# A change to a kernel

A Trainium2 kernel in raw Bass. Each change is traced through the code before it is run; then its result is given, and at the end why.

## The inputs

From the reference program:

~~~python
kernel_name = 'mk_recurrent_d2_jaxref_r8_05c400'
~~~

The reference program's inputs, by name, type and shape:

~~~text
L0_attn_X: float32 [4, 1024, 128]
L0_attn_W_qkv: float32 [128, 3072]
L0_attn_W_out: float32 [1024, 128]
L0_ffn_router_w: float32 [8, 128]
L0_ffn_w_fc: float32 [8, 512, 128]
L0_ffn_w_proj: float32 [8, 128, 512]
L0_ffn_shared_fc: float32 [512, 128]
L0_ffn_shared_proj: float32 [128, 512]
L1_attn_dt: float32 [64]
L1_attn_A: float32 [64]
L1_attn_Bmat: float32 [128, 64]
L1_attn_C: float32 [64, 128]
L1_attn_D: float32 [128]
L1_attn_norm_w: float32 [128]
L1_ffn_w_gate: float32 [352, 128]
L1_ffn_w_up: float32 [352, 128]
L1_ffn_w_down: float32 [128, 352]
~~~

## The kernel

This version passes the check below. Parts that the changes do not touch are left out, as marked.

~~~python
import concourse.bass as bass
from concourse import mybir
from contextlib import ExitStack
F32 = mybir.dt.float32
F32R = mybir.dt.float32r
U32 = mybir.dt.uint32
ALU = mybir.AluOpType
ACT = mybir.ActivationFunctionType
AX = mybir.AxisListType
B, T, D = 4, 1024, 128
NT = B * T
P = 128
TILES = NT // P
TPB = T // P
CH = 512
NCH = NT // CH
H, DH = 16, 64
PAIRS = H // 2
E, FF = 8, 512
NE = E + 1
FT = FF // P
S = 64
INNER = 352
IB = [(0, 128), (128, 128), (256, 96)]
BLK = 16
LN_EPS = 1e-5
# ... lines 27 to 39 stand in the diff
    logits = sb("logits", [P, TILES, E], F32)
    top = sb("top", [P, TILES, 8], F32)
    top_i = sb("top_i", [P, TILES, 8], U32)
# ... lines 43 to 48 stand in the diff
    pick2 = sb("pick2", [P, TILES, E], F32)
    comb = sb("comb", [P, TILES, NE], F32)
    comb_hl = sb("comb_hl", [P, TILES, 2 * NE], F32R)
    iota8 = sb("iota8", [P, E], F32)
    ps_t = [pb(f"ps_t{i}", [P, TPB * P]) for i in range(2)]
    ps_lg = pb("ps_lg", [P, TILES * E])
# ... lines 55 to 63 stand in the diff
    rw_done = sem("rw_done")
# ... lines 65 to 228 stand in the diff
    hi_done = sem("moe_hi_done")
    lo_done = sem("moe_lo_done")
    down_done = sem("down_done")
    cb_ready = sem("cb_ready")
# ... lines 233 to 362 stand in the diff
    KT = T // P
    STEPS = 2 * KT
    CK = 2 * STEPS
    SCALE = DH ** -0.5
    NM = 8
    K2R = DH + NM
    NPR = 8
    HALVES = 16
    PER_STEP = HALVES // KT
    EARLY = 2
    COPIED = 4 * 16
    PARTS = 4
    ADDS = 2 * (KT - 1)
    ADD0 = 8
    qkv = sb("qkv_raw", [P, PAIRS, 3, 2 * DH], F32)
    wout = sb("wout_raw", [P, PAIRS, D], F32)
    w_hi = sb("w_hi", [P, 3, 2 * DH], F32R)
    w_lo = sb("w_lo", [P, 3, 2 * DH], F32R)
    wo = [sb(f"wo{i}", [P, D], F32) for i in range(2)]
    Q1 = [[sb(f"Q1_{p}{x}", [P, T], F32R) for x in range(2)] for p in range(2)]
    Q2 = [[sb(f"Q2_{p}{x}", [K2R, T], F32R) for x in range(2)] for p in range(2)]
    K1 = [[sb(f"K1_{p}{x}", [P, T], F32R) for x in range(2)] for p in range(2)]
    K2 = [[sb(f"K2_{p}{x}", [K2R, T], F32R) for x in range(2)] for p in range(2)]
    vT = sb("vT", [P, T], F32)
# ... lines 387 to 400 left out
    w_in = sem("attn_w_in")
# ... lines 402 to 413 left out
    hi_done = sem("qk_hi_done")
# ... lines 415 to 426 left out
    LAST = ["den1", "out1"]
# ... lines 428 to 432 left out
    READ = {"a": xa_done, "v": xv_done}
# ... lines 434 to 461 left out
    with nc.Block() as block:
        @block.sync
        def _(sp):
            sp.dma_start(qkv[:, :, :, :], g.inp["qkv_d"]).then_inc(w_in, 16)
            sp.dma_start(wout[:, :, :], g.inp["wout_d"]).then_inc(w_in, 16)
            sp.dma_start(mask[DH:K2R, :, :], g.inp["mask_d"]).then_inc(w_in, 16)
            def copies(n, par):
                for name in ("K0", "K1", "Q0", "Q1"):
                    sp.wait_ge(hi_done, rounded(n, name))
                    cols = slice(int(name[1]) * CH, (int(name[1]) + 1) * CH)
                    for x in range(2):
                        if name[0] == "K":
                            sp.dma_start(K1[par][x][DH:P, cols].bitcast(F32), K1[par][x][0:DH, cols].bitcast(F32)).then_inc(k_copied, 16)
                        else:
                            sp.dma_start(Q2[par][x][0:DH, cols].bitcast(F32), Q1[par][x][0:DH, cols].bitcast(F32)).then_inc(q_copied, 16)
            copies(None, 0)
            for n, par in pairs(sp):
                copies(n, 1 - par)
            sp.wait_ge(k_copied, COPIED * (N + 1))
            sp.wait_ge(q_copied, COPIED * (N + 1))
        @block.tensor
        def _(pe):
            def other(n, par, name, b):
# ... lines 485 to 499 left out
                if name[0] in "KQ" or name in ("V0", "V1"):
                    c = "QKV".index(name[0])
                    tok = bass.ds(b * T + int(name[1]) * CH, CH)
# ... lines 503 to 535 left out
            def values(n, par, t):
                hf, kt = divmod(t, KT)
                for x in range(2):
# ... lines 539 to 541 left out
                    nc.tensor.matmul(ps_v[hf][rows, :], V[par][:, kt, rows], probs[:, k % NPR, :],
                                     start=kt == 0, stop=kt == KT - 1).then_inc(pv_done, 1)
# ... lines 544 to 584 left out
            for name in LAST:
                other(N, 0, name, 0)
        @block.scalar
        def _(act):
            def stage(n, par):
                nc.scalar.activation(wo[1 - par][:, :], wout[:, bass.ds((n + 1) % PAIRS, 1), :].rearrange("p a d -> p (a d)"), ACT.Copy)
                nc.scalar.activation(w_hi[:, :, :].rearrange("p c d -> p (c d)"),
                                     qkv[:, bass.ds((n + 2) % PAIRS, 1), :, :].rearrange("p a c d -> p (a c d)"),
                                     ACT.Copy).then_inc(w_staged, 1)
            def read(n, name, par):
                if READER[name] == "v" and name[0] not in "KQ":
                    return
                o = bank(n, name)
                act.wait_ge(x_ready, nth(n, name))
                if name[0] in "KQ":
                    cols = slice(int(name[1]) * CH, (int(name[1]) + 1) * CH)
                    for x in range(2):
                        rows = o[x * DH:(x + 1) * DH, :]
                        ins = nc.scalar.activation((K1 if name[0] == "K" else Q1)[par][x][0:DH, cols], rows, ACT.Copy)
                    ins.then_inc(hi_done, 1)
                elif name in ("V0", "V1"):
                    cols = slice(int(name[1]) * CH, (int(name[1]) + 1) * CH)
                    nc.scalar.activation(vT[:, cols], o[:, :], ACT.Copy).then_inc(xa_done, 1)
                elif name in ("VT0", "VT1"):
# ... lines 609 to 614 stand in the diff
            nc.scalar.activation(wo[0][:, :], wout[:, 0, :], ACT.Copy)
            nc.scalar.activation(wo[1][:, :], wout[:, 1, :], ACT.Copy)
            nc.scalar.activation(w_hi[:, :, :], qkv[:, 0, :, :], ACT.Copy).then_inc(w_staged, 1)
            for name in FIRST:
                read(None, name, 0)
                if name == "V1":
                    nc.scalar.activation(w_hi[:, :, :], qkv[:, 1, :, :], ACT.Copy).then_inc(w_staged, 1)
            for n, par in pairs(act):
                for t in range(STEPS):
                    for x in range(2):
                        k = 2 * t + x
                        act.wait_ge(s_ready, n * CK + k + 1)
                        if x == 0:
                            if t >= 4:
# ... lines 629 to 632 left out
                        nc.scalar.activation(probs[:, k % NPR, :], ps_s[x][:, :], ACT.Exp, scale=SCALE).then_inc(p_done, 1)
# ... lines 634 to 637 left out
        @block.gpsimd
        def _(pool):
            def rest(src):
                nc.gpsimd.tensor_tensor(w_lo[:, :, :].rearrange("p c d -> p (c d)"), src,
                                        w_hi[:, :, :].rearrange("p c d -> p (c d)").bitcast(F32),
                                        ALU.subtract).then_inc(wlo_staged, 1)
# ... lines 644 to 647 left out
            pool.sem_inc(add_done, ADD0 - 6)
# ... lines 649 to 652 left out
            for n, par in pairs(pool):
                for t in range(STEPS):
# ... lines 655 to 657 left out
                    if kt:
                        for x in range(2):
# ... lines 660 to 663 left out
                            acc = psum_k[hf][x][:, :]
                            nc.gpsimd.tensor_tensor(acc, probs[:, (k - 2) % NPR, :] if kt == 1 else acc,
                                                    probs[:, k % NPR, :], ALU.add).then_inc(add_done, 1)
# ... lines 667 to 670 left out
        def _(v):
            def half_max(unit, i):
# ... lines 673 to 675 left out
                nc.vector.tensor_reduce(mxh[:, i // 2, i % 2:i % 2 + 1], ps_m[i % 2][:, :], AX.X, ALU.max).then_inc(m_done, 1)
                if i == HALVES - 1:
                    v.wait_ge(m_done, unit * HALVES + HALVES)
                    nc.vector.tensor_reduce(mx[:, :], mxh[:, :, :], AX.X, ALU.max).then_inc(mx_done, 1)
            def inverse(n, hf, part):
                name = f"den{hf}"
                cols = slice(part * P, (part + 1) * P)
# ... lines 683 to 686 left out
            def normalise(n, hf):
                v.wait_ge(xv_done, reads(n, f"den{hf}"))
                if hf == 0:
                    v.wait_ge(pv_done, n * CK + CK // 2)
                nc.vector.tensor_tensor(attn[:, :], ps_v[hf][:, :], rden[:, :], ALU.mult).then_inc(attn_done, 1)
            def read(n, name, par):
# ... lines 693 to 695 left out
                if name[0] in "KQ":
                    v.wait_ge(hi_done, rounded(n, name))
                    cols = slice(int(name[1]) * CH, (int(name[1]) + 1) * CH)
                    for x in range(2):
                        hi = K1 if name[0] == "K" else Q1
                        low = K2[par][x][0:DH, cols] if name[0] == "K" else Q1[par][x][DH:P, cols]
                        ins = nc.vector.tensor_tensor(low, o[x * DH:(x + 1) * DH, :], hi[par][x][0:DH, cols].bitcast(F32), ALU.subtract)
                    ins.then_inc(xv_done, 1)
                elif name[:3] == "max":
# ... lines 705 to 713 left out
                    v.sem_inc(xv_done, 1)
                else:
# ... lines 716 to 718 left out
                    tok = bass.ds(pair // PAIRS * T + int(name[3]) * CH, CH)
                    nc.vector.tensor_tensor(g.sT[:, tok], o[:, :], g.sT[:, tok], ALU.add).then_inc(xv_done, 1)
            nc.vector.memset(g.sT[:, :], 0.0).then_inc(preset, 1)
            v.wait_ge(w_in, 48)
# ... lines 723 to 750 left out
def quantise(nc, v, q_step, base, streams):
    n = len(streams)
    for k in range(QS):
        for i, (x, s, rs, val, m) in enumerate(streams):
            p, nb, _ = x.shape
            wide = [p, nb, BLK]
# ... lines 757 to 775 left out
def layer1(nc, ctx, g):
    sb, pb, sem = g.scope(ctx)
# ... lines 778 to 783 left out
    LAST = NCH - 1
# ... lines 785 to 787 left out
    stats = sb("stats", [P, 2, TPB, 6], F32)
    mv = sb("mean_var", [P, 2, TPB, 2], F32)
    var_eps = sb("var_eps", [P, 2, TPB], F32)
    rstd = sb("rstd2", [P, 2, TPB], F32)
    msq = sb("mean_sq", [P, TPB], F32)
    rrms = sb("rrms", [P, 2, TPB], F32)
    mhalf = sb("mhalf2", [P, TPB], F32)
# ... lines 795 to 823 left out
    up = sb("up", [P, 2, INNER], F32)
# ... lines 825 to 832 left out
    ps_c = pb("ps_c1", [P, T])
# ... lines 834 to 838 left out
    ps_o = ps_d[:, 0:CH]
    x_in = [sem(f"x1_in{b}") for b in range(B)]
    c_in = sem("l1_consts_in")
    w_in = sem("l1_weights_in")
# ... lines 843 to 848 left out
    var_done = sem("var2_done")
    rstd_step = sem("rstd2_step")
    xn_done = sem("xn2_done")
# ... lines 852 to 896 left out
    def last(c):
        return isinstance(c, int) and c == LAST
# ... lines 899 to 905 left out
    with nc.Block() as block:
        @block.sync
        def _(sp):
            sp.wait_ge(w_zero, 1)
            for k, w in enumerate((g.inp["w_gate_d"], g.inp["w_up_d"])):
                for j, (lo, n) in enumerate(IB):
                    sp.dma_start(w_gu[0:n, 3 * k + j, :], w[lo:lo + n, :]).then_inc(w_in, 16)
            sp.dma_start(w_dn[:, :], g.inp["w_down_d"]).then_inc(w_in, 16)
            for b in range(B):
                sp.dma_start(x1[:, rows(b), :], g.inp["X"][b].rearrange("(n p) d -> p n d", p=P)).then_inc(x_in[b], 16)
                if b == 0:
                    for dst, src in ((bmat, g.inp["Bmat_d"]), (cmat, g.inp["C_d"]), (dcol, g.inp["D_d"]), (nw, g.inp["norm_w_d"]), (dt, g.inp["dt_d"]), (acol, g.inp["A_d"])):
                        sp.dma_start(dst[:, :], src).then_inc(c_in, 16)
            with sp.Fori(0, NCH) as c:
                sp.wait_ge(o_done, c + 1)
                dst = g.out[bass.ds(c // HALF, 1), bass.ds(c % HALF * CH, CH), :].rearrange("a (n p) d -> p (a n) d", p=P)
                sp.dma_start(dst, out_t[:, :, :]).then_inc(stored, 16)
            sp.wait_ge(stored, 16 * NCH + 1)
# ... lines 924 to 976 left out
            def body(c):
                if not no_input(c):
                    quantised_input(c + 2, steps_before(c) + X_END)
                if not first(c):
                    pool.wait_ge(hT_ready, c)
                for i, end in enumerate((X_END, A_END) if no_input(c) else (A_END, B_END)):
                    pool.wait_ge(q_step, steps_before(c) + end)
                    scaled(hq[:, i * HT:(i + 1) * HT, :].rearrange("p t (n k) -> p (t n) k", k=BLK), q_h[i]).then_inc(hq_done, 1)
                    if not last(c):
                        hidden(c + 1, i)
                if not first(c):
                    gated(c - 1)
# ... lines 989 to 1039 left out
            def body(c):
                if not first(c):
                    gate(c - 1)
                if not last(c):
                    input_T(c + 1)
                    gate_up(c + 1)
                if first(c):
                    recurrence()
                act.wait_ge(hT_ready, c + 1)
                for j, (lo, n) in enumerate(IB):
                    ins = nc.scalar.activation(hqT[0:n, j, :], ps_h[j][0:n, :], ACT.Copy)
                ins.then_inc(hT_done, 1)
# ... lines 1052 to 1054 left out
        def _(v):
            n = 0
            def step(ins):
                nonlocal n
                n += 1
                ins.then_inc(chain, 1)
                v.wait_ge(chain, n)
# ... lines 1062 to 1072 left out
            def moments(b):
                x = x1[:, rows(b), :].rearrange("p n d -> p (n d)")
                v.wait_ge(x_in[b], 16)
                v.wait_ge(prT_ready, b + 1)
                if b >= 2:
                    v.wait_ge(rstd_step, 5 * (b - 2) + 2)
                nc.vector.tensor_tensor(x, (ps_a, ps_b)[b % 2][:, :], x, ALU.add).then_inc(x1_done, 1)
                v.wait_ge(x1_done, b + 1)
                for t in range(TPB):
                    ins = nc.vector.bn_stats(stats[:, b % 2, t, :], x1[:, b * TPB + t, :])
                step(ins)
                for t in range(TPB):
                    ins = nc.vector.bn_aggr(mv[:, b % 2, t, :], stats[:, b % 2, t, :])
                step(ins)
                nc.vector.tensor_scalar(var_eps[:, b % 2, :], mv[:, b % 2, :, 1], LN_EPS, None, ALU.add).then_inc(var_done, 1)
            def normalise(b):
                v.wait_ge(rstd_step, 5 * b + 1)
                for t in range(TPB):
                    i = b * TPB + t
                    ins = nc.vector.tensor_scalar(xn[:, i, :], x1[:, i, :], mv[:, b % 2, t, 0:1], rstd[:, b % 2, t:t + 1],
                                                  ALU.subtract, ALU.mult)
                ins.then_inc(xn_done, 1)
# ... lines 1095 to 1114 left out
            def body(c):
# ... lines 1116 to 1143 left out
        def _(pe):
            def products(b):
# ... lines 1146 to 1148 left out
                for t in range(TPB):
                    tok = slice(b * T + t * P, b * T + (t + 1) * P)
# ... lines 1151 to 1163 left out
            for b in range(B):
# ... lines 1165 to 1177 left out
                for k in range(HALF):
                    cols = slice(k * CH, (k + 1) * CH)
# ... lines 1180 to 1186 left out
            def gate_up(c):
                pe.wait_ge(xqT_done, c + 1)
                for t in range(TC):
                    if not first(c) or t >= 2:
                        pe.wait_ge(sg_done, c * TC + t - 1)
                    tok = slice(t * P, (t + 1) * P)
                    nc.tensor.matmul(ps_gate[t % 2], xqT[:, tok], wT_gu[:, 0:INNER], start=True, stop=True)
                    nc.tensor.matmul(ps_up[t % 2], xqT[:, tok], wT_gu[:, INNER:2 * INNER], start=True, stop=True).then_inc(gu_ready, 1)
# ... lines 1195 to 1199 left out
            pe.wait_ge(x1_done, B)
            input_T(0)
            gate_up(0)
            pe.wait_ge(ud_done, B)
# ... lines 1204 to 1211 left out
            def body(c):
# ... lines 1213 to 1217 left out
                if first(c):
                    recurrence()
                    pe.wait_ge(y_done, NCH)
# ... lines 1221 to 1234 left out
            pe.wait_ge(o_done, LAST)
            token_rows(LAST)
class Shared:
    def __init__(self, nc):
        self.nc = nc
    def scope(self, ctx):
        nc = self.nc
        def sb(name, shape, dt):
            return ctx.enter_context(nc.sbuf_tensor(name, shape, dt))
        def pb(name, shape):
            return ctx.enter_context(nc.psum_tensor(name, shape, F32))
        def sem(name):
            return ctx.enter_context(nc.semaphore(name))
        return sb, pb, sem
def program(nc, args, out):
    g = Shared(nc)
    g.inp = args
    g.out = out
    with ExitStack() as ctx:
        sb, pb, sem = g.scope(ctx)
        g.ident = sb("ident", [P, P], F32)
        g.gT = sb("gT", [P, NT], F32)
        g.sT = sb("sT", [P, NT], F32)
        with ExitStack() as layer0:
            sb0, _, _ = g.scope(layer0)
            g.xh = sb0("xh", [P, NT], F32R)
            g.xl = sb0("xl", [P, NT], F32R)
# ... lines 1262 to 1267 stand in the diff
                    layer0_experts(nc, stage, g)
            with ExitStack() as stage:
                layer0_attention(nc, stage, g)
        with ExitStack() as stage:
            layer1(nc, stage, g)
def layouts(np, a):
    c = np.ascontiguousarray
    up = np.concatenate([a["L0_ffn_w_fc"], a["L0_ffn_shared_fc"][None]])
    dn = np.concatenate([a["L0_ffn_w_proj"], a["L0_ffn_shared_proj"][None]])
    wq = a["L0_attn_W_qkv"].reshape(D, PAIRS, 2 * DH, 3)
    sel = np.zeros((2 * NE, NE, P), np.float32)
    for e in range(NE):
        sel[e, e] = sel[NE + e, e] = 1.0
    mask = np.zeros((2, 8, 4, P), np.float32)
    for x in range(2):
        for j in range(4):
            mask[x, 4 * x + j, j] = -1.0
    return {
        "X": c(a["L0_attn_X"]),
        "ident_d": np.eye(P, dtype=np.float32),
        "iota8_d": c(np.broadcast_to(np.arange(E, dtype=np.float32), (P, E))),
        "router_wT": c(a["L0_ffn_router_w"].T),
        "upT": c(up.transpose(0, 2, 1)),
        "dnT": c(dn.transpose(0, 2, 1).reshape(NE, FT, P, D).transpose(0, 2, 1, 3).reshape(NE, P, FF)),
# ... lines 1292 to 1318 left out
~~~

## The check

Each version is built for the chip and then run in the instruction-level simulator with its race detector on. The run must end, and the outputs must be finite and agree with the reference within bounds. A version can fail by a data race, a semaphore race, a deadlock, NaN or inf, wrong values, a read of memory that it has not written, or a refusal by the build. The simulator fills memory that was never written with NaN and refuses most reads of bytes that still belong to an earlier tile.

## Change 1, to the kernel above

~~~diff
--- before.py
+++ after.py
@@ -27,13 +27,16 @@
 RMS_EPS = 1e-6
 def layer0_norm_and_router(nc, ctx, g):
     sb, pb, sem = g.scope(ctx)
-    x_tok = sb("x_tok", [P, TILES, D], F32)
-    sq = sb("ln_sq", [P, 2, TPB, D], F32)
-    sums = sb("ln_sums", [P, B, TPB], F32)
-    neg_mean = sb("ln_neg_mean", [P, B, TPB], F32)
-    var = sb("ln_var", [P, B, TPB], F32)
+    NW = 3
+    x_tok = g.sT[:, :].rearrange("p (n d) -> p n d", d=D)
+    stats = sb("ln_stats", [P, 2, TPB, 6], F32)
+    mv = sb("ln_mean_var", [P, B, TPB, 2], F32)
+    var_eps = sb("ln_var_eps", [P, B, TPB], F32)
     rstd = sb("ln_rstd", [P, B, TPB], F32)
     mhalf = sb("ln_mhalf", [P, TPB], F32)
+    up_raw = sb("up_raw", [P, NW, FF], F32)
+    dn_raw = sb("dn_raw", [P, NW, FF], F32)
+    sel_raw = sb("sel_raw", [2 * NE, NE * P], F32)
     rw_raw = sb("rw_raw", [P, E], F32)
     rw_hi = sb("rw_hi", [P, E], F32R)
     rw_lo = sb("rw_lo", [P, E], F32R)
@@ -43,6 +46,7 @@
     top_f = sb("top_f", [P, TILES, 2], F32)
     gap = sb("gap", [P, TILES], F32)
     ratio = sb("ratio", [P, TILES], F32)
+    total = sb("total", [P, TILES], F32)
     w1 = sb("w1", [P, TILES], F32)
     w2 = sb("w2", [P, TILES], F32)
     pick = sb("pick", [P, TILES, E], F32)
@@ -55,9 +59,14 @@
     ps_c = pb("ps_c", [P, 2 * CH])
     x_in = [sem(f"x_in{b}") for b in range(B)]
     consts_in = sem("consts_in")
-    dve = sem("ln_dve")
-    sq_done = sem("sq_done")
+    w_in = [sem(f"moe_w_in{e}") for e in range(NE)]
+    w_hi_done = sem("w_hi_done")
+    w_lo_done = sem("w_lo_done")
+    mh_done = sem("mh_done")
+    stats_done = sem("stats_done")
+    var_done = sem("var_done")
     rstd_done = sem("rstd_done")
+    xn_done = sem("xn_done")
     xt_ready = sem("xt_ready")
     hi_done = sem("hi_done")
     lo_done = sem("lo_done")
@@ -65,164 +74,214 @@
     lg_ready = sem("lg_ready")
     gap_done = sem("gap_done")
     ratio_done = sem("ratio_done")
+    route = sem("route")
     comb_done = sem("comb_done")
     ct_ready = sem("ct_ready")
     ct_done = sem("ct_done")
-    xn_done = sem("xn_done")
-    mh_done = sem("mh_done")
+    def tiles(b):
+        return slice(b * TPB, (b + 1) * TPB)
+    def cols(b):
+        return slice(b * T, (b + 1) * T)
     with nc.Block() as block:
         @block.sync
         def _(sp):
+            def weights(e):
+                if e >= NW:
+                    sp.wait_ge(w_lo_done, 2 * (e - NW) + 2)
+                sp.dma_start(up_raw[:, e % NW, :], g.inp["upT"][e]).then_inc(w_in[e], 16)
+                sp.dma_start(dn_raw[:, e % NW, :], g.inp["dnT"][e]).then_inc(w_in[e], 16)
             for b in range(B):
-                sp.dma_start(x_tok[:, b * TPB:(b + 1) * TPB, :],
-                             g.inp["X"][b].rearrange("(n p) d -> p n d", p=P)).then_inc(x_in[b], 16)
+                sp.dma_start(x_tok[:, tiles(b), :], g.inp["X"][b].rearrange("(n p) d -> p n d", p=P)).then_inc(x_in[b], 16)
                 if b == 0:
                     sp.dma_start(g.ident[:, :], g.inp["ident_d"]).then_inc(consts_in, 16)
                     sp.dma_start(rw_raw[:, :], g.inp["router_wT"]).then_inc(consts_in, 16)
                     sp.dma_start(iota8[:, :], g.inp["iota8_d"]).then_inc(consts_in, 16)
+                    sp.dma_start(sel_raw[:, :], g.inp["sel_d"]).then_inc(consts_in, 16)
+            for e in range(NE):
+                weights(e)
         @block.gpsimd
         def _(pool):
+            def inverse_std(b):
+                pool.wait_ge(var_done, b + 1)
+                nc.gpsimd.tensor_tensor(rstd[:, b, :], var_eps[:, b, :], mhalf[:, :], ALU.pow).then_inc(rstd_done, 1)
+            def rest(e):
+                for k, (raw, hi, lo) in enumerate(((up_raw, g.up_hi, g.up_lo), (dn_raw, g.dn_hi, g.dn_lo))):
+                    pool.wait_ge(w_hi_done, 2 * e + k + 1)
+                    nc.gpsimd.tensor_tensor(lo[:, e, :], raw[:, e % NW, :], hi[:, e, :].bitcast(F32), ALU.subtract).then_inc(w_lo_done, 1)
             nc.gpsimd.memset(mhalf[:, :], -0.5).then_inc(mh_done, 1)
             pool.wait_ge(mh_done, 1)
             for b in range(B):
-                pool.wait_ge(dve, 5 * b + 5)
-                nc.gpsimd.tensor_tensor(rstd[:, b, :], var[:, b, :], mhalf[:, :], ALU.pow).then_inc(rstd_done, 1)
+                inverse_std(b)
+            for e in range(NE):
+                rest(e)
         @block.scalar
         def _(act):
-            for b in range(B):
-                act.wait_ge(dve, 5 * b + 3)
-                nc.scalar.activation(sq[:, b % 2], x_tok[:, b * TPB:(b + 1) * TPB, :],
-                                     ACT.Square).then_inc(sq_done, 1)
-                if b:
-                    act.wait_ge(xt_ready, b)
-                    nc.scalar.activation(g.xh[:, (b - 1) * T:b * T], ps_t[(b - 1) % 2][:, :],
-                                         ACT.Copy).then_inc(hi_done, 1)
-            act.wait_ge(xt_ready, B)
-            nc.scalar.activation(g.xh[:, (B - 1) * T:B * T], ps_t[(B - 1) % 2][:, :], ACT.Copy).then_inc(hi_done, 1)
-            act.wait_ge(gap_done, 1)
-            nc.scalar.activation(ratio[:, :], gap[:, :], ACT.Exp).then_inc(ratio_done, 1)
-            for q in range(TILES // 8):
-                act.wait_ge(ct_ready, q + 1)
-                nc.scalar.activation(g.combT[:, q * 2 * CH:(q + 1) * 2 * CH], ps_c[0:2 * NE, :],
-                                     ACT.Copy).then_inc(ct_done, 1)
+            def high(b):
+                act.wait_ge(xt_ready, b + 1)
+                nc.scalar.activation(g.xh[:, cols(b)], ps_t[b % 2][:, :], ACT.Copy).then_inc(hi_done, 1)
+            def second(b):
+                act.wait_ge(gap_done, b + 1)
+                nc.scalar.activation(ratio[:, tiles(b)], gap[:, tiles(b)], ACT.Exp).then_inc(ratio_done, 1)
+            def routing(b):
+                act.wait_ge(ct_ready, b + 1)
+                nc.scalar.activation(g.combT[:, cols(b)], ps_c[0:2 * NE, :], ACT.Copy).then_inc(ct_done, 1)
+            def weights(e):
+                act.wait_ge(w_in[e], 32)
+                nc.scalar.activation(g.up_hi[:, e, :], up_raw[:, e % NW, :], ACT.Copy).then_inc(w_hi_done, 1)
+                nc.scalar.activation(g.dn_hi[:, e, :], dn_raw[:, e % NW, :], ACT.Copy).then_inc(w_hi_done, 1)
+            act.wait_ge(consts_in, 64)
+            nc.scalar.activation(g.sel[:, :], sel_raw[:, :], ACT.Copy)
+            high(0)
+            high(1)
+            weights(0)
+            high(2)
+            second(0)
+            weights(1)
+            high(3)
+            second(1)
+            routing(0)
+            weights(2)
+            second(2)
+            routing(1)
+            weights(3)
+            second(3)
+            routing(2)
+            weights(4)
+            routing(3)
+            for e in range(5, NE):
+                weights(e)
         @block.vector
         def _(v):
-            v.wait_ge(consts_in, 48)
-            nc.vector.tensor_copy(rw_hi[:, :], rw_raw[:, :]).then_inc(rw_done, 1)
-            v.wait_ge(rw_done, 1)
-            nc.vector.tensor_tensor(rw_lo[:, :], rw_raw[:, :], rw_hi[:, :].bitcast(F32),
-                                    ALU.subtract).then_inc(rw_done, 1)
-            def lo(b):
-                v.wait_ge(hi_done, b + 1)
-                nc.vector.tensor_tensor(g.xl[:, b * T:(b + 1) * T], ps_t[b % 2][:, :],
-                                        g.xh[:, b * T:(b + 1) * T].bitcast(F32), ALU.subtract).then_inc(lo_done, 1)
-            for b in range(B):
-                x = x_tok[:, b * TPB:(b + 1) * TPB, :]
-                v.wait_ge(x_in[b], 16)
-                nc.vector.tensor_reduce(sums[:, b, :], x, AX.X, ALU.add).then_inc(dve, 1)
-                v.wait_ge(dve, 5 * b + 1)
-                nc.vector.tensor_scalar(neg_mean[:, b, :], sums[:, b, :], -1.0 / D, None, ALU.mult).then_inc(dve, 1)
-                v.wait_ge(dve, 5 * b + 2)
-                nc.vector.tensor_tensor(x, x, neg_mean[:, b, :].unsqueeze(2).to_broadcast([P, TPB, D]),
-                                        ALU.add).then_inc(dve, 1)
-                if b:
-                    lo(b - 1)
-                v.wait_ge(sq_done, b + 1)
-                nc.vector.tensor_reduce(sums[:, b, :], sq[:, b % 2], AX.X, ALU.add).then_inc(dve, 1)
-                v.wait_ge(dve, 5 * b + 4)
-                nc.vector.tensor_scalar(var[:, b, :], sums[:, b, :], 1.0 / D, LN_EPS,
-                                        ALU.mult, ALU.add).then_inc(dve, 1)
-                v.wait_ge(rstd_done, b + 1)
-                nc.vector.tensor_tensor(x, x, rstd[:, b, :].unsqueeze(2).to_broadcast([P, TPB, D]),
-                                        ALU.mult).then_inc(xn_done, 1)
-            lo(B - 1)
             n = 0
             def step(ins):
                 nonlocal n
                 n += 1
-                ins.then_inc(comb_done, 1)
-                v.wait_ge(comb_done, n)
-            v.wait_ge(lg_ready, 1)
-            step(nc.vector.tensor_copy(logits[:, :, :].rearrange("p n e -> p (n e)"), ps_lg[:, :]))
-            for t in range(TILES):
-                ins = nc.vector.max(top[:, t, :], logits[:, t, :])
-            step(ins)
-            for t in range(TILES):
-                ins = nc.vector.max_index(top_i[:, t, :], top[:, t, :], logits[:, t, :])
-            step(ins)
-            step(nc.vector.tensor_copy(top_f[:, :, :], top_i[:, :, 0:2]))
-            nc.vector.tensor_tensor(gap[:, :], top[:, :, 1], top[:, :, 0], ALU.subtract).then_inc(gap_done, 1)
-            v.wait_ge(ratio_done, 1)
-            step(nc.vector.tensor_scalar(gap[:, :], ratio[:, :], 1.0, None, ALU.add))
-            step(nc.vector.reciprocal(w1[:, :], gap[:, :]))
-            step(nc.vector.tensor_tensor(w2[:, :], w1[:, :], ratio[:, :], ALU.mult))
-            io = iota8[:, :].unsqueeze(1).to_broadcast([P, TILES, E])
-            step(nc.vector.tensor_tensor(pick[:, :, :], io, top_f[:, :, 0:1].to_broadcast([P, TILES, E]), ALU.is_equal))
-            step(nc.vector.tensor_tensor(pick2[:, :, :], io, top_f[:, :, 1:2].to_broadcast([P, TILES, E]), ALU.is_equal))
-            step(nc.vector.tensor_tensor(pick[:, :, :], pick[:, :, :], w1[:, :].unsqueeze(2).to_broadcast([P, TILES, E]), ALU.mult))
-            step(nc.vector.tensor_tensor(pick2[:, :, :], pick2[:, :, :], w2[:, :].unsqueeze(2).to_broadcast([P, TILES, E]), ALU.mult))
-            step(nc.vector.memset(comb[:, :, E:NE], 1.0))
-            step(nc.vector.tensor_tensor(comb[:, :, 0:E], pick[:, :, :], pick2[:, :, :], ALU.add))
-            step(nc.vector.tensor_copy(comb_hl[:, :, 0:NE], comb[:, :, :]))
-            step(nc.vector.tensor_tensor(comb_hl[:, :, NE:2 * NE], comb[:, :, :], comb_hl[:, :, 0:NE].bitcast(F32), ALU.subtract))
-            g.comb_steps = n
+                ins.then_inc(route, 1)
+                v.wait_ge(route, n)
+            def moments(b):
+                v.wait_ge(x_in[b], 16)
+                for t in range(TPB):
+                    ins = nc.vector.bn_stats(stats[:, b % 2, t, :], x_tok[:, b * TPB + t, :])
+                ins.then_inc(stats_done, 1)
+                v.wait_ge(stats_done, 2 * b + 1)
+                for t in range(TPB):
+                    ins = nc.vector.bn_aggr(mv[:, b, t, :], stats[:, b % 2, t, :])
+                ins.then_inc(stats_done, 1)
+                v.wait_ge(stats_done, 2 * b + 2)
+                nc.vector.tensor_scalar(var_eps[:, b, :], mv[:, b, :, 1], LN_EPS, None, ALU.add).then_inc(var_done, 1)
+            def normalise(b):
+                v.wait_ge(rstd_done, b + 1)
+                for t in range(TPB):
+                    x = x_tok[:, b * TPB + t, :]
+                    ins = nc.vector.tensor_scalar(x, x, mv[:, b, t, 0:1], rstd[:, b, t:t + 1], ALU.subtract, ALU.mult)
+                ins.then_inc(xn_done, 1)
+            def low(b):
+                v.wait_ge(hi_done, b + 1)
+                nc.vector.tensor_tensor(g.xl[:, cols(b)], ps_t[b % 2][:, :], g.xh[:, cols(b)].bitcast(F32), ALU.subtract).then_inc(lo_done, 1)
+            def two_largest(b):
+                v.wait_ge(lg_ready, b + 1)
+                step(nc.vector.tensor_copy(logits[:, tiles(b), :].rearrange("p n e -> p (n e)"), ps_lg[:, b * TPB * E:(b + 1) * TPB * E]))
+                for t in range(b * TPB, (b + 1) * TPB):
+                    ins = nc.vector.max(top[:, t, :], logits[:, t, :])
+                step(ins)
+                nc.vector.tensor_tensor(gap[:, tiles(b)], top[:, tiles(b), 1], top[:, tiles(b), 0], ALU.subtract).then_inc(gap_done, 1)
+                for t in range(b * TPB, (b + 1) * TPB):
+                    ins = nc.vector.max_index(top_i[:, t, :], top[:, t, :], logits[:, t, :])
+                step(ins)
+                step(nc.vector.tensor_copy(top_f[:, tiles(b), :], top_i[:, tiles(b), 0:2]))
+            def softmax_of_two(b):
+                r = tiles(b)
+                wide = [P, TPB, E]
+                io = iota8[:, :].unsqueeze(1).to_broadcast(wide)
+                nc.vector.tensor_tensor(pick[:, r, :], io, top_f[:, r, 0:1].to_broadcast(wide), ALU.is_equal)
+                nc.vector.tensor_tensor(pick2[:, r, :], io, top_f[:, r, 1:2].to_broadcast(wide), ALU.is_equal)
+                nc.vector.memset(comb[:, r, E:NE], 1.0)
+                v.wait_ge(ratio_done, b + 1)
+                step(nc.vector.tensor_scalar(total[:, r], ratio[:, r], 1.0, None, ALU.add))
+                step(nc.vector.reciprocal(w1[:, r], total[:, r]))
+                nc.vector.tensor_tensor(pick[:, r, :], pick[:, r, :], w1[:, r].unsqueeze(2).to_broadcast(wide), ALU.mult)
+                step(nc.vector.tensor_tensor(w2[:, r], w1[:, r], ratio[:, r], ALU.mult))
+                step(nc.vector.tensor_tensor(pick2[:, r, :], pick2[:, r, :], w2[:, r].unsqueeze(2).to_broadcast(wide), ALU.mult))
+                step(nc.vector.tensor_tensor(comb[:, r, 0:E], pick[:, r, :], pick2[:, r, :], ALU.add))
+                step(nc.vector.tensor_copy(comb_hl[:, r, 0:NE], comb[:, r, :]))
+                nc.vector.tensor_tensor(comb_hl[:, r, NE:2 * NE], comb[:, r, :], comb_hl[:, r, 0:NE].bitcast(F32), ALU.subtract).then_inc(comb_done, 1)
+            moments(0)
+            v.wait_ge(consts_in, 64)
+            nc.vector.tensor_copy(rw_hi[:, :], rw_raw[:, :]).then_inc(rw_done, 1)
+            v.wait_ge(rw_done, 1)
+            nc.vector.tensor_tensor(rw_lo[:, :], rw_raw[:, :], rw_hi[:, :].bitcast(F32), ALU.subtract).then_inc(rw_done, 1)
+            normalise(0)
+            moments(1)
+            normalise(1)
+            moments(2)
+            low(0)
+            normalise(2)
+            moments(3)
+            low(1)
+            two_largest(0)
+            normalise(3)
+            low(2)
+            two_largest(1)
+            softmax_of_two(0)
+            low(3)
+            two_largest(2)
+            softmax_of_two(1)
+            two_largest(3)
+            softmax_of_two(2)
+            softmax_of_two(3)
         @block.tensor
         def _(pe):
-            pe.wait_ge(consts_in, 48)
-            for b in range(B):
+            def transposed(b):
                 pe.wait_ge(xn_done, b + 1)
                 if b >= 2:
                     pe.wait_ge(lo_done, b - 1)
                 for t in range(TPB):
                     ins = nc.tensor.transpose(ps_t[b % 2][:, t * P:(t + 1) * P], x_tok[:, b * TPB + t, :], g.ident[:, :])
                 ins.then_inc(xt_ready, 1)
+            def router(b):
+                pe.wait_ge(lo_done, b + 1)
+                for t in range(b * TPB, (b + 1) * TPB):
+                    tok = slice(t * P, (t + 1) * P)
+                    out = ps_lg[:, t * E:(t + 1) * E]
+                    nc.tensor.matmul(out, g.xh[:, tok], rw_hi[:, :], start=True, stop=False)
+                    nc.tensor.matmul(out, g.xh[:, tok], rw_lo[:, :], start=False, stop=False)
+                    ins = nc.tensor.matmul(out, g.xl[:, tok], rw_hi[:, :], start=False, stop=True)
+                ins.then_inc(lg_ready, 1)
+            def routing(b):
+                pe.wait_ge(comb_done, b + 1)
+                if b:
+                    pe.wait_ge(ct_done, b)
+                for t in range(TPB):
+                    ins = nc.tensor.transpose(ps_c[0:2 * NE, t * P:(t + 1) * P], comb_hl[:, b * TPB + t, :].bitcast(F32), g.ident[:, :])
+                ins.then_inc(ct_ready, 1)
+            pe.wait_ge(consts_in, 64)
             pe.wait_ge(rw_done, 2)
-            for t in range(TILES):
-                if t % TPB == 0:
-                    pe.wait_ge(lo_done, t // TPB + 1)
-                tok = slice(t * P, (t + 1) * P)
-                out = ps_lg[:, t * E:(t + 1) * E]
-                nc.tensor.matmul(out, g.xh[:, tok], rw_hi[:, :], start=True, stop=False)
-                nc.tensor.matmul(out, g.xh[:, tok], rw_lo[:, :], start=False, stop=False)
-                ins = nc.tensor.matmul(out, g.xl[:, tok], rw_hi[:, :], start=False, stop=True)
-            ins.then_inc(lg_ready, 1)
-            pe.wait_ge(comb_done, g.comb_steps)
-            for q in range(TILES // 8):
-                if q:
-                    pe.wait_ge(ct_done, q)
-                for t in range(8):
-                    ins = nc.tensor.transpose(ps_c[0:2 * NE, t * P:(t + 1) * P],
-                                              comb_hl[:, q * 8 + t, :].bitcast(F32), g.ident[:, :])
-                ins.then_inc(ct_ready, 1)
+            transposed(0)
+            transposed(1)
+            router(0)
+            transposed(2)
+            router(1)
+            transposed(3)
+            router(2)
+            routing(0)
+            router(3)
+            for b in range(1, B):
+                routing(b)
 def layer0_experts(nc, ctx, g):
     sb, pb, sem = g.scope(ctx)
     KT = NE * FT
     LAG = 3
-    NR, NH, NZ = 3, 4, 4
-    NW = 2
-    up_raw = sb("up_raw", [P, NW, FF], F32)
-    dn_raw = sb("dn_raw", [P, NW, FF], F32)
-    up_hi = sb("up_hi", [P, NE, FF], F32R)
-    up_lo = sb("up_lo", [P, NE, FF], F32R)
-    dn_hi = sb("dn_hi", [P, NE, FF], F32R)
-    dn_lo = sb("dn_lo", [P, NE, FF], F32R)
-    sel_raw = sb("sel_raw", [2 * NE, NE * P], F32)
-    sel = sb("sel", [2 * NE, NE * P], F32R)
+    NR, NH, NZ, NO = 3, 4, 4, 3
+    LAST = NCH - 1
     r = sb("relu", [P, NR, CH], F32)
     r2 = sb("relu2", [P, NR, CH], F32)
     h_hi = sb("h_hi", [P, NH, CH], F32R)
     h_lo = sb("h_lo", [P, NH, CH], F32R)
-    cbs = sb("cbs", [P, 2, CH], F32)
+    cbs = sb("cbs", [P, NO, CH], F32)
     tmp = sb("moe_tmp", [P, CH], F32)
-    acc = sb("moe_acc", [P, CH], F32)
     ps_z = [pb(f"ps_z{i}", [P, CH]) for i in range(NZ)]
-    ps_o = [pb(f"ps_o{i}", [P, CH]) for i in range(2)]
+    ps_o = [pb(f"ps_o{i}", [P, CH]) for i in range(NO)]
     ps_cb = pb("ps_cb", [P, CH])
-    w_in = [sem(f"moe_w_in{e}") for e in range(NE)]
-    sel_in = sem("sel_in")
-    sel_done = sem("sel_done")
-    w_hi_done = sem("w_hi_done")
-    w_lo_done = sem("w_lo_done")
     z_ready = sem("z_ready")
     relu_done = sem("relu_done")
     sq_done = sem("moe_sq_done")
@@ -233,130 +292,119 @@
     cbs_done = sem("cbs_done")
     mix_done = sem("mix_done")
     acc_done = sem("acc_done")
-    g_done = sem("g_done")
+    def last(c):
+        return isinstance(c, int) and c == LAST
     with nc.Block() as block:
-        @block.sync
-        def _(sp):
-            sp.dma_start(sel_raw[:, :], g.inp["sel_d"]).then_inc(sel_in, 16)
-            for e in range(NE):
-                if e >= NW:
-                    sp.wait_ge(w_lo_done, 2 * (e - NW) + 2)
-                sp.dma_start(up_raw[:, e % NW, :], g.inp["upT"][e]).then_inc(w_in[e], 16)
-                sp.dma_start(dn_raw[:, e % NW, :], g.inp["dnT"][e]).then_inc(w_in[e], 16)
         @block.tensor
         def _(pe):
-            pe.wait_ge(sel_done, 1)
-            with pe.Fori(0, NCH) as c:
+            def up(c, k):
+                e, j = divmod(k, FT)
                 chunk = bass.ds(c * CH, CH)
-                def route(e):
-                    nc.tensor.matmul(ps_cb[:, :], sel[:, e * P:(e + 1) * P], g.combT[:, chunk],
+                w = slice(j * P, (j + 1) * P)
+                z = ps_z[k % NZ][:, :]
+                pe.wait_ge(relu_done, c * KT + k + 1)
+                nc.tensor.matmul(z, g.up_hi[:, e, w], g.xh[:, chunk], start=True, stop=False)
+                nc.tensor.matmul(z, g.up_hi[:, e, w], g.xl[:, chunk], start=False, stop=False)
+                nc.tensor.matmul(z, g.up_lo[:, e, w], g.xh[:, chunk], start=False, stop=True).then_inc(z_ready, 1)
+                if j == 0:
+                    pe.wait_ge(cbs_done, c * NE + e + 1)
+                    nc.tensor.matmul(ps_cb[:, :], g.sel[:, e * P:(e + 1) * P], g.combT[:, chunk],
                                      start=True, stop=True).then_inc(cb_ready, 1)
-                def up(k):
-                    e, j = divmod(k, FT)
-                    pe.wait_ge(w_lo_done, 2 * e + 1)
-                    if k >= NZ:
-                        pe.wait_ge(relu_done, c * KT + k - NZ + 1)
-                    w = slice(j * P, (j + 1) * P)
-                    z = ps_z[k % NZ][:, :]
-                    nc.tensor.matmul(z, up_hi[:, e, w], g.xh[:, chunk], start=True, stop=False)
-                    nc.tensor.matmul(z, up_hi[:, e, w], g.xl[:, chunk], start=False, stop=False)
-                    nc.tensor.matmul(z, up_lo[:, e, w], g.xh[:, chunk], start=False, stop=True).then_inc(z_ready, 1)
-                def down(k):
-                    e, j = divmod(k, FT)
-                    if j == 0:
-                        pe.wait_ge(w_lo_done, 2 * e + 2)
-                        if e >= 2:
-                            pe.wait_ge(mix_done, c * NE + e - 1)
-                    pe.wait_ge(lo_done, c * KT + k + 1)
-                    w = slice(j * P, (j + 1) * P)
-                    o = ps_o[e % 2][:, :]
-                    nc.tensor.matmul(o, dn_hi[:, e, w], h_hi[:, k % NH, :], start=j == 0, stop=False)
-                    nc.tensor.matmul(o, dn_lo[:, e, w], h_hi[:, k % NH, :], start=False, stop=False)
-                    nc.tensor.matmul(o, dn_hi[:, e, w], h_lo[:, k % NH, :], start=False,
-                                     stop=j == FT - 1).then_inc(down_done, 1)
-                for k in range(KT + LAG):
-                    if k < KT:
-                        if k and k % FT == 0:
-                            pe.wait_ge(cbs_done, c * NE + k // FT)
-                        up(k)
-                        if k % FT == 0:
-                            route(k // FT)
-                    if k >= LAG:
-                        down(k - LAG)
+            def down(c, k):
+                e, j = divmod(k, FT)
+                if j == 0:
+                    pe.wait_ge(mix_done, c * NE + e + 1)
+                pe.wait_ge(lo_done, NR + c * KT + k + 1)
+                w = slice(j * P, (j + 1) * P)
+                o = ps_o[e % NO][:, :]
+                nc.tensor.matmul(o, g.dn_hi[:, e, w], h_hi[:, k % NH, :], start=j == 0, stop=False)
+                nc.tensor.matmul(o, g.dn_lo[:, e, w], h_hi[:, k % NH, :], start=False, stop=False)
+                nc.tensor.matmul(o, g.dn_hi[:, e, w], h_lo[:, k % NH, :], start=False,
+                                 stop=j == FT - 1).then_inc(down_done, 1)
+            def body(c):
+                for k in range(KT):
+                    if k + LAG < KT:
+                        up(c, k + LAG)
+                    elif not last(c):
+                        up(c + 1, k + LAG - KT)
+                    down(c, k)
+            for k in range(LAG):
+                up(0, k)
+            with pe.Fori(0, LAST) as c:
+                body(c)
+            body(LAST)
         @block.scalar
         def _(act):
-            act.wait_ge(sel_in, 16)
-            nc.scalar.activation(sel[:, :], sel_raw[:, :], ACT.Copy).then_inc(sel_done, 1)
-            for e in range(NE):
-                act.wait_ge(w_in[e], 32)
-                nc.scalar.activation(up_hi[:, e, :], up_raw[:, e % NW, :], ACT.Copy).then_inc(w_hi_done, 1)
-                nc.scalar.activation(dn_hi[:, e, :], dn_raw[:, e % NW, :], ACT.Copy).then_inc(w_hi_done, 1)
-            with act.Fori(0, NCH) as c:
-                def high(k):
-                    act.wait_ge(sq_done, c * KT + k + 1)
-                    if k >= NH:
-                        act.wait_ge(down_done, c * KT + k - NH + 1)
-                    nc.scalar.activation(h_hi[:, k % NH, :], r2[:, k % NR, :], ACT.Copy).then_inc(hi_done, 1)
-                for k in range(KT + 1):
-                    if k < KT:
-                        act.wait_ge(z_ready, c * KT + k + 1)
-                        if k >= NR:
-                            act.wait_ge(sq_done, c * KT + k - NR + 1)
-                        nc.scalar.activation(r[:, k % NR, :], ps_z[k % NZ][:, :], ACT.Relu).then_inc(relu_done, 1)
-                        if k % FT == 2:
-                            e = k // FT
-                            act.wait_ge(cb_ready, c * NE + e + 1)
-                            if e >= 2:
-                                act.wait_ge(mix_done, c * NE + e - 1)
-                            nc.scalar.activation(cbs[:, e % 2, :], ps_cb[:, :], ACT.Copy).then_inc(cbs_done, 1)
-                    if k >= 1:
-                        high(k - 1)
-                act.wait_ge(acc_done, (c + 1) * NE)
-                nc.scalar.activation(g.gT[:, bass.ds(c * CH, CH)], acc[:, :], ACT.Silu).then_inc(g_done, 1)
+            def relu(c, k):
+                e, j = divmod(k, FT)
+                act.wait_ge(z_ready, c * KT + k + 1)
+                act.wait_ge(sq_done, c * KT + k + 1)
+                nc.scalar.activation(r[:, k % NR, :], ps_z[k % NZ][:, :], ACT.Relu).then_inc(relu_done, 1)
+                if j == 2:
+                    act.wait_ge(cb_ready, c * NE + e + 1)
+                    act.wait_ge(mix_done, c * NE + e + 1)
+                    nc.scalar.activation(cbs[:, e % NO, :], ps_cb[:, :], ACT.Copy).then_inc(cbs_done, 1)
+            def high(c, k):
+                act.wait_ge(sq_done, NR + c * KT + k + 1)
+                act.wait_ge(down_done, c * KT + k + 1)
+                nc.scalar.activation(h_hi[:, k % NH, :], r2[:, k % NR, :], ACT.Copy).then_inc(hi_done, 1)
+            def body(c):
+                for k in range(KT):
+                    if k + 1 < KT:
+                        relu(c, k + 1)
+                    elif not last(c):
+                        relu(c + 1, 0)
+                    high(c, k)
+            act.sem_inc(relu_done, NZ)
+            act.sem_inc(cbs_done, 1)
+            relu(0, 0)
+            with act.Fori(0, LAST) as c:
+                body(c)
+            body(LAST)
         @block.gpsimd
         def _(pool):
+            pool.sem_inc(sq_done, NR)
             with pool.Fori(0, NCH) as c:
                 for k in range(KT):
-                    pool.wait_ge(relu_done, c * KT + k + 1)
-                    if k >= NR:
-                        pool.wait_ge(lo_done, c * KT + k - NR + 1)
+                    pool.wait_ge(relu_done, NZ + c * KT + k + 1)
+                    pool.wait_ge(lo_done, c * KT + k + 1)
                     nc.gpsimd.tensor_tensor(r2[:, k % NR, :], r[:, k % NR, :], r[:, k % NR, :],
                                             ALU.mult).then_inc(sq_done, 1)
         @block.vector
         def _(v):
-            for e in range(NE):
-                v.wait_ge(w_hi_done, 2 * e + 1)
-                nc.vector.tensor_tensor(up_lo[:, e, :], up_raw[:, e % NW, :], up_hi[:, e, :].bitcast(F32),
-                                        ALU.subtract).then_inc(w_lo_done, 1)
-                v.wait_ge(w_hi_done, 2 * e + 2)
-                nc.vector.tensor_tensor(dn_lo[:, e, :], dn_raw[:, e % NW, :], dn_hi[:, e, :].bitcast(F32),
-                                        ALU.subtract).then_inc(w_lo_done, 1)
-            nc.vector.memset(tmp[:, 0:1], 0.0).then_inc(g_done, 1)
-            with v.Fori(0, NCH) as c:
-                def mix(e):
-                    v.wait_ge(down_done, c * KT + (e + 1) * FT)
-                    v.wait_ge(cbs_done, c * NE + e + 1)
-                    if e == 0:
-                        v.wait_ge(g_done, c + 1)
-                        nc.vector.tensor_tensor(acc[:, :], ps_o[0][:, :], cbs[:, 0, :], ALU.mult).then_inc(mix_done, 1)
-                        v.wait_ge(mix_done, c * NE + 1)
-                        v.sem_inc(acc_done, 1)
-                    else:
-                        if e >= 2:
-                            v.wait_ge(acc_done, c * NE + e)
-                        nc.vector.tensor_tensor(tmp[:, :], ps_o[e % 2][:, :], cbs[:, e % 2, :],
-                                                ALU.mult).then_inc(mix_done, 1)
-                        v.wait_ge(mix_done, c * NE + e + 1)
-                        nc.vector.tensor_tensor(acc[:, :], acc[:, :], tmp[:, :], ALU.add).then_inc(acc_done, 1)
-                for k in range(KT + 1):
-                    if k < KT:
-                        v.wait_ge(hi_done, c * KT + k + 1)
-                        nc.vector.tensor_tensor(h_lo[:, k % NH, :], r2[:, k % NR, :], h_hi[:, k % NH, :].bitcast(F32),
-                                                ALU.subtract).then_inc(lo_done, 1)
-                    e = (k - FT - LAG) // FT
-                    if k >= FT + LAG and (k - FT - LAG) % FT == 1:
-                        mix(e)
-                mix(NE - 1)
+            def low(c, k):
+                v.wait_ge(hi_done, c * KT + k + 1)
+                nc.vector.tensor_tensor(h_lo[:, k % NH, :], r2[:, k % NR, :], h_hi[:, k % NH, :].bitcast(F32),
+                                        ALU.subtract).then_inc(lo_done, 1)
+            def mix(c, e):
+                acc = g.gT[:, bass.ds(c * CH, CH)]
+                v.wait_ge(down_done, NH + c * KT + (e + 1) * FT)
+                v.wait_ge(cbs_done, c * NE + e + 2)
+                if e == 0:
+                    nc.vector.tensor_tensor(acc, ps_o[0][:, :], cbs[:, 0, :], ALU.mult).then_inc(mix_done, 1)
+                    v.wait_ge(mix_done, NO + c * NE + 1)
+                    v.sem_inc(acc_done, 1)
+                else:
+                    v.wait_ge(acc_done, c * NE + e)
+                    nc.vector.tensor_tensor(tmp[:, :], ps_o[e % NO][:, :], cbs[:, e % NO, :], ALU.mult).then_inc(mix_done, 1)
+                    v.wait_ge(mix_done, NO + c * NE + e + 1)
+                    nc.vector.tensor_tensor(acc, acc, tmp[:, :], ALU.add).then_inc(acc_done, 1)
+            def body(c):
+                for k in range(KT):
+                    low(c, k)
+                    if k % FT == FT - 1:
+                        e = k // FT - 1
+                        if e >= 0:
+                            mix(c, e)
+                        elif not (isinstance(c, int) and c == 0):
+                            mix(c - 1, NE - 1)
+            v.sem_inc(down_done, NH)
+            v.sem_inc(lo_done, NR)
+            v.sem_inc(mix_done, NO)
+            body(0)
+            with v.Fori(1, NCH) as c:
+                body(c)
+            mix(LAST, NE - 1)
 def layer0_attention(nc, ctx, g):
     sb, pb, sem = g.scope(ctx)
     N = B * PAIRS
@@ -609,6 +657,7 @@
                     half = int(name[2])
                     tiles = V[par][:, 4 * half:4 * half + 4, :].rearrange("p t d -> p (t d)")
                     nc.scalar.activation(tiles, o[:, :], ACT.Copy).then_inc(xa_done, 1)
+            nc.scalar.activation(g.gT[:, :], g.gT[:, :], ACT.Silu)
             act.wait_ge(preset, 3)
             nc.scalar.activation(warm[:, :], ones[:, 0:1], ACT.Exp)
             act.wait_ge(w_in, 48)
@@ -1262,6 +1311,11 @@
             with ExitStack() as ffn:
                 sb1, _, _ = g.scope(ffn)
                 g.combT = sb1("combT", [2 * NE, NT], F32R)
+                g.sel = sb1("sel", [2 * NE, NE * P], F32R)
+                g.up_hi = sb1("up_hi", [P, NE, FF], F32R)
+                g.up_lo = sb1("up_lo", [P, NE, FF], F32R)
+                g.dn_hi = sb1("dn_hi", [P, NE, FF], F32R)
+                g.dn_lo = sb1("dn_lo", [P, NE, FF], F32R)
                 with ExitStack() as stage:
                     layer0_norm_and_router(nc, stage, g)
                 with ExitStack() as stage:
~~~

### Trace

1. The hunks, in order.
   - Router declarations: `x_tok` becomes a view of `g.sT`. New are `stats`, `mv`, `var_eps`, `total`, `up_raw`/`dn_raw` with `NW = 3`, and `sel_raw`.
   - Router semaphores: `w_in[e]`, `w_hi_done`, `w_lo_done`, `stats_done`, `var_done`, `route`.
   - Router bodies: weight splitting moves in, and routing runs per batch `b`. `ps_t`, `ps_lg` and `ps_c` are touched per batch.
   - Experts: three `ps_o` banks and three `cbs` slots, credits through `sem_inc`, `up` running ahead by LAG = 3, and accumulation straight into `g.gT`.
   - Attention: one in-place Silu over `g.gT`.
   - `program`: `g.sel` and the four weight arrays are allocated in the `ffn` scope.

2. SBUF space. ident, gT, sT, xh and xl take 512 + 4·16384 = 66048 bytes per partition. combT is 16384, sel 4608 and the weights 4·18432 = 73728, giving 160768. The experts add 6144+6144+8192+8192+6144+2048 = 36864, so 197632. The router adds about 27.4 KB, so about 188 KB. Both lie below about 208 KiB. Expert PSUM is 4+3+1 = 8 banks, which fits.

3. Is `g.sT` free for `x_tok`? In the printed lines its next writer is the attention `memset(g.sT)`, in a later Block. The view has 4096/128 = 32 tiles, matching TILES.

4. Router statistics. `moments(0)` waits `x_in[0]` at 16, raises `stats_done` to 1 then 2 with waits between, and writes `var_eps`. `moments(2)` reuses stats slot 0, whose aggregation was awaited at `2*b+2`. GpSimd writes `rstd` after `var_done`, and `normalise(b)` waits `rstd_done`. PE waits `xn_done`. For b = 2, `lo_done >= 1` protects `ps_t[0]`.

5. Weights. `w_in[e]` gets exactly 32 from two DMAs, so 32 is full completion. `weights(3)` on SP waits `w_lo_done >= 2`, which is both remainders of e = 0. Each remainder waited for its high part, so both readers of the slot have finished. `consts_in` has four DMAs and every waiter takes 64. `sel_raw` is read only after that.

6. Could the router deadlock? GpSimd starts `rest(0)` after `var_done = 4`. Besides the loads, DVE reaches `moments(3)` needing only `hi_done >= 1` and rstd. ACT needs `xt_ready` 1 and 2, then `w_in[0]`, then `xt_ready` 3, which follows `router(0)` and `lo_done >= 1`. Later, `softmax_of_two(3)` needs `second(3)`. That sits behind `routing(1)`, fed by `comb_done` 2 and `ct_done` 1, and behind `weights(3)`, fed by `rest(0)`. No cycle appears.

7. DVE same-engine hazards in `softmax_of_two`. `pick` is written, then two awaited steps follow before its multiply. `w2` is stepped before `pick2` reads it. The multiply of `pick` precedes the awaited `w2` step, hence precedes the addition. The skill page on VectorE asks for a wait on same-engine read-after-write, and each read here has one at or after the producer on this in-order queue.

8. `ps_lg` is [128, 256] fp32, 1024 bytes per partition. All four batches' columns are 256 bytes each, so they share one bank if the tensor starts on a bank boundary. It follows two 4096-byte tensors, so it starts at byte 8192 in declaration order, which is bank 4. Formerly one read followed all matmuls via `lg_ready`. Now `two_largest(b)` waits only `lg_ready >= b + 1`. Can PE be writing the bank then?

9. PE order is `router(0)`, `transposed(2)`, `router(1)`. `router(1)` waits `lo_done >= 2`. DVE order is `normalise(2)`, `moments(3)`, `low(1)`, `two_largest(0)`. `low(1)` raises `lo_done` to 2. By then `lg_ready` is probably already 1, since `router(0)` needed only `lo_done >= 1`. `transposed(2)` needed `xn_done = 3`, which came before all of `moments(3)`. So the same event releases PE's 24 matmuls of `router(1)` into columns 64..127 and DVE's `tensor_copy` of columns 0..63.

10. Does anything close that pair? The only waits between them are `lg_ready >= 1` (`router(0)` finished) and `lo_done >= 2` (`low(1)` finished). No PE wait names `route` or `gap_done` before `router(1)`. `transposed(3)` waits `xn_done >= 4`, which follows `two_largest(0)`, but it comes after `router(1)`. The bytes are disjoint but the bank and all four quadrants are shared. The Trainium skill's page on PSUM says a TensorE write and a VectorE read of one bank and quadrant at once raise PSUM_COLLISION even on disjoint columns.

11. Other batches. `two_largest(1)` follows `low(2)`, whose `lo_done = 3` releases `router(2)` once `transposed(3)` is done: the same exposure. `two_largest(2)` follows `low(3)`, while `router(3)` waits `lo_done >= 4` and sits behind `routing(0)`: exposed too. `two_largest(3)` is after every matmul on `ps_lg`. Values are not damaged by `start=True`: it clears bits, not data, and no accumulation group stays open across tiles.

12. `ps_c`: `routing(b)` waits `ct_done >= b`, and ACT's read waits `ct_ready`, so these alternate. `ps_t[0]` and `ps_t[1]` occupy separate pairs of banks. Readers ACT and DVE are chained by `hi_done`.

13. Expert credits. DVE issues `sem_inc(down_done, 4)`, then `lo_done` 3, then `mix_done` 3. PE's `down(0,0)` waits `mix_done >= 1`, so its increments of `down_done` follow the credit. `relu_done` and `cbs_done` are raised only by ACT, `sq_done` only by GpSimd. For k = 4, `up` waits `relu_done >= 5`, which is relu 0. `high(4)` waits `down_done >= 5`, which is down 0. GpSimd square 3 waits `lo_done >= 4`, which is low 0. KT = 36 divides by 3 and 4, and NE = 9 by 3, so slots carry across chunks.

14. Expert progress. `mix(0,0)` runs after `low(0,7)` and needs down 3 and `cbs_done >= 2`. `down(c,8)` needs `mix_done` 9c+3, which is `mix(c-1,8)`, run at k = 3. The last trip ends with `mix(7, 8)` after body(7). `tmp` reuse waits `acc_done >= c*NE + e`. This pipeline neither stalls nor overwrites.

15. Silu on ACT reads `gT`, finished in the previous Block, and `layer1` comes in a later one. In-place elementwise with 4096 elements is legal on ScalarE. Attention accesses to `gT`, if any, are in lines left out.

16. Weighing. Everything traced closes except `ps_lg`: DVE reads its bank while PE writes other columns, released by the same `lo_done` increment, with no ordering wait. Bytes do not overlap, so detection depends on the check counting bank conflicts, which it lists under races. The likeliest outcome is a bank conflict between `router(1)` and the copy in `two_largest(0)`. A pass remains possible if only bytes are compared.

Verdict before the run: it fails with a data race (chance of passing: 40 in 100).

### Result

The version failed with a data race.

~~~text
PsumBankConflict: PSUM bank conflict (core 0): PE WRITE(ps_lg) and the earlier DVE READ(ps_lg) both use PSUM bank 4, partitions 0-31, and nothing orders them: the earlier instruction is DVE instruction #97 and engine PE is only synchronized with DVE instructions through #96.
Prior Instruction I-305 : DVE TensorCopy wait:S[lg_ready]>=1 out=[dt.float32@logits_set:[[256, 128], [1, 64]]] in=[dt.float32@ps_lg_set:[[256, 128], [1, 64]]]  update:S[route]++1
Current Instruction I-543 :  PE Matmult wait:S[lo_done]>=2 out=[dt.float32@ps_lg_set+64:[[256, 128], [1, 8]]] in=[dt.float32r@rw_hi_set:[[8, 128], [1, 8]], dt.float32r@xh_set+1024:[[4096, 128], [1, 128]]] start_tensor_calc=True stop_tensor_calc=False tile_size=(128, 128) tile_position=(0, 0) 
~~~

## Trying a fix

Steps 9 and 10 found it: I-305 copies `ps_lg` columns 0..63 for `two_largest(0)`, while I-543, released by `lo_done` 2, starts `router(1)` at offset 64 in bank 4. `router(b)` must wait for the preceding copy; `gap_done >= b` supplies that for every batch.

~~~diff
--- before.py
+++ after.py
@@ -241,4 +241,6 @@
             def router(b):
                 pe.wait_ge(lo_done, b + 1)
+                if b:
+                    pe.wait_ge(gap_done, b)
                 for t in range(b * TPB, (b + 1) * TPB):
                     tok = slice(t * P, (t + 1) * P)
~~~

`gap_done` b follows the awaited copy and maxima of `two_largest(b - 1)`, so PE enters the bank after the read. That routine needs only `lg_ready` b, raised earlier by `router(b - 1)`; before the third, `softmax_of_two(0)` needs `second(0)`, which does not need `router(3)`. Thus no cycle appears. No space or counter total changes. The chief remaining risk is a fault in the experts or attention that this early stop hid. Chance of passing: 87 in 100.

The patched version passed the check.

The pass confirms that the added waits build, close the reported conflict and let the run end with values within bounds; the check finds no fault behind it. The patch cures the fault, and was not run on a chip. `gap_done` also covers the maxima and the subtraction, so `router(b)` gives up overlap with those as well as with the copy. The three waits were tested together only, so none is proven alone.

## Why change 1 failed

The Trainium skill's page on PSUM decides it: two engines must be kept apart per bank and 32-partition quadrant, even on disjoint columns. Before the change, one copy of `ps_lg` followed the last matmul through a single `lg_ready` increment. A chip would be harmed if the two accesses overlapped in time (not run): it raises PSUM_COLLISION, and colliding reads mostly return wrong data.

The trace in hindsight. The forecast before the first run was right. Step 10 decided it: no PE wait ahead of `router(1)` covers the copy. Step 8's bank is confirmed. Step 16 is wrong that the check lists bank conflicts under races: its text names data races and does not mention banks. The failed run settles that step's doubt whether the check counts bank conflicts between disjoint bytes: it does, as a data race. Step 11's later pairs, `router(2)` against `two_largest(1)` and `router(3)` against `two_largest(2)`, recount as exposed. The failed run reported only the first pair, and in the patched version the `gap_done` wait orders all three. Step 9's "probably already 1" is a guess about timing that the finding does not need. Steps 3 and 15 rest partly on left-out lines.

To carry over. When one PSUM evacuation after all matmuls is split into per-batch reads, check for each read whether later batches' matmuls write the same bank in the same quadrants, and whether a wait on that read or on something ordered after it, not on the instruction before it, orders them.
